# Edge-window fetch: wider indirect loads over the whole edge list, and a new layout of the window buffers inside the relation-weight storage

A Trainium2 kernel in raw Bass, reviewed for correctness before it was run.

## The reference

~~~python
import numpy as np
import jax
import jax.numpy as jnp
def _softmax(x, axis=-1):
    return jax.nn.softmax(x, axis=axis)
def _gelu(x):
    return jax.nn.gelu(x, approximate=True)
def _silu(x):
    return jax.nn.silu(x)
def _sigmoid(x):
    return jax.nn.sigmoid(x)
def _layernorm(x, axis=-1, eps=1e-05):
    m = jnp.mean(x, axis=axis, keepdims=True)
    v = jnp.var(x, axis=axis, keepdims=True)
    return (x - m) / jnp.sqrt(v + eps)
def _scatter_add(tgt, idx, src, axis=0):
    return tgt.at[idx].add(src)
def _segment_sum(src, seg, n):
    return jax.ops.segment_sum(src, seg, n)
kernel_name = 'mk_gps_d1_gnn_r8_4bd44c'
def setup_inputs(seed: int=0):
    np.random.seed(seed)
    _w = jnp.asarray
    def _rec_inputs():
        import jax
        import jax.numpy as jnp
        _gk = jax.random.key(seed)
        x = -0.0003713 + 1 * jax.random.normal(jax.random.fold_in(_gk, 1), (6250, 256), jnp.float32)
        _s = jax.random.randint(jax.random.fold_in(_gk, 2), (100000,), 0, 6250, jnp.int32)
        _d = jax.random.randint(jax.random.fold_in(_gk, 3), (100000,), 0, 6250, jnp.int32)
        _loop = jnp.arange(6250, dtype=jnp.int32)
        src = jnp.concatenate([_s, _d, _loop])
        dst = jnp.concatenate([_d, _s, _loop])
        _o = jnp.argsort(dst, stable=True)
        src = src[_o]
        dst = dst[_o]
        edge_type_16 = jax.random.randint(jax.random.fold_in(_gk, 12), (206250,), 0, 16, jnp.int32)
        return (x, src, dst, edge_type_16)
    x, src, dst, edge_type_16 = _rec_inputs()
    def _L0_gnn_setup():
        import jax, jax.numpy as jnp
        import numpy as np
        NUM_NODES = 6250
        NUM_RELATIONS = 16
        HIDDEN_DIM = 256
        NUM_EDGES = 100000
        key = jax.random.key(seed)
        k_x, k_ei, k_et, k_wr, k_ws, k_b = jax.random.split(key, 6)
        x = jax.random.normal(k_x, (NUM_NODES, HIDDEN_DIM), dtype=jnp.float32)
        edge_index = jax.random.randint(k_ei, (2, NUM_EDGES), 0, NUM_NODES, dtype=jnp.int64)
        edge_type = jax.random.randint(k_et, (NUM_EDGES,), 0, NUM_RELATIONS, dtype=jnp.int64)
        lim = float(np.sqrt(6.0 / (HIDDEN_DIM + HIDDEN_DIM)))
        W_rel = jax.random.uniform(k_wr, (NUM_RELATIONS, HIDDEN_DIM, HIDDEN_DIM), minval=-lim, maxval=lim, dtype=jnp.float32)
        W_self = jax.random.uniform(k_ws, (HIDDEN_DIM, HIDDEN_DIM), minval=-lim, maxval=lim, dtype=jnp.float32)
        bias = jnp.zeros((HIDDEN_DIM,), dtype=jnp.float32)
        return {'x': x, 'edge_index': edge_index, 'edge_type': edge_type, 'W_rel': W_rel, 'W_self': W_self, 'bias': bias}
    _L0_gnn_all = _L0_gnn_setup()
    _L0_gnn_in = {k: v for k, v in _L0_gnn_all.items() if k in ('W_rel', 'W_self', 'bias')}
    del _L0_gnn_all
    def _L0_mix_setup():
        import math
        import jax, jax.numpy as jnp
        import numpy as np
        EPS_DIV = 1e-07
        EPS_NORM = 1e-12
        def _l2_normalize(x, axis):
            n = jnp.sqrt(jnp.sum(x * x, axis=axis, keepdims=True))
            return x / jnp.maximum(n, EPS_NORM)
        key = jax.random.key(seed)
        ks = jax.random.split(key, 5)
        b, N, C = (8, 512, 256)
        x = jax.random.normal(ks[0], (b, N, C), dtype=jnp.float32)
        W_qkv = jax.random.normal(ks[1], (C, 3 * C), dtype=jnp.float32) * (1.0 / math.sqrt(C))
        b_qkv = jax.random.normal(ks[2], (3 * C,), dtype=jnp.float32) * 0.02
        W_out = jax.random.normal(ks[3], (C, C), dtype=jnp.float32) * (1.0 / math.sqrt(C))
        b_out = jax.random.normal(ks[4], (C,), dtype=jnp.float32) * 0.02
        return {'x': x, 'W_qkv': W_qkv, 'b_qkv': b_qkv, 'W_out': W_out, 'b_out': b_out}
    _L0_mix_all = _L0_mix_setup()
    _L0_mix_in = {k: v for k, v in _L0_mix_all.items() if k in ('W_qkv', 'b_qkv', 'W_out', 'b_out')}
    del _L0_mix_all
    def _L0_ffn_setup():
        import jax, jax.numpy as jnp
        import numpy as np
        B, A = (512, 8)
        IN, OUT = (256, 256)
        SH1, SH2 = (256, 128)
        EH1, EH2 = (128, 64)
        E, TOPK = (4, 2)
        def _shared_mlp(x, W1, b1, W2, b2, W3, b3):
            h = jax.nn.relu(x @ W1 + b1)
            h = jax.nn.relu(h @ W2 + b2)
            return h @ W3 + b3
        def _experts_mlp(x, eW1, eb1, eW2, eb2, eW3, eb3):
            h = jax.nn.relu(jnp.einsum('baf,efh->ebah', x, eW1) + eb1[:, None, None, :])
            h = jax.nn.relu(jnp.einsum('ebah,ehg->ebag', h, eW2) + eb2[:, None, None, :])
            o = jnp.einsum('ebag,ego->ebao', h, eW3) + eb3[:, None, None, :]
            return jnp.moveaxis(o, 0, -1)
        key = jax.random.key(seed)
        ks = jax.random.split(key, 16)
        s = 0.05
        return {'x': jax.random.normal(ks[0], (B, A, IN), jnp.float32), 'sW1': jax.random.normal(ks[1], (IN, SH1), jnp.float32) * s, 'sb1': jnp.zeros((SH1,), jnp.float32), 'sW2': jax.random.normal(ks[2], (SH1, SH2), jnp.float32) * s, 'sb2': jnp.zeros((SH2,), jnp.float32), 'sW3': jax.random.normal(ks[3], (SH2, OUT), jnp.float32) * s, 'sb3': jnp.zeros((OUT,), jnp.float32), 'eW1': jax.random.normal(ks[4], (E, IN, EH1), jnp.float32) * s, 'eb1': jnp.zeros((E, EH1), jnp.float32), 'eW2': jax.random.normal(ks[5], (E, EH1, EH2), jnp.float32) * s, 'eb2': jnp.zeros((E, EH2), jnp.float32), 'eW3': jax.random.normal(ks[6], (E, EH2, OUT), jnp.float32) * s, 'eb3': jnp.zeros((E, OUT), jnp.float32), 'gW': jax.random.normal(ks[7], (IN, E), jnp.float32) * s, 'gb': jnp.zeros((E,), jnp.float32)}
    _L0_ffn_all = _L0_ffn_setup()
    _L0_ffn_in = {k: v for k, v in _L0_ffn_all.items() if k in ('sW1', 'sb1', 'sW2', 'sb2', 'sW3', 'sb3', 'eW1', 'eb1', 'eW2', 'eb2', 'eW3', 'eb3', 'gW', 'gb')}
    del _L0_ffn_all
    return {'x': x, 'src': src, 'dst': dst, 'edge_type_16': edge_type_16, 'L0_gnn_W_rel': _L0_gnn_in['W_rel'], 'L0_gnn_W_self': _L0_gnn_in['W_self'], 'L0_gnn_bias': _L0_gnn_in['bias'], 'L0_mix_W_qkv': _L0_mix_in['W_qkv'], 'L0_mix_b_qkv': _L0_mix_in['b_qkv'], 'L0_mix_W_out': _L0_mix_in['W_out'], 'L0_mix_b_out': _L0_mix_in['b_out'], 'L0_ffn_sW1': _L0_ffn_in['sW1'], 'L0_ffn_sb1': _L0_ffn_in['sb1'], 'L0_ffn_sW2': _L0_ffn_in['sW2'], 'L0_ffn_sb2': _L0_ffn_in['sb2'], 'L0_ffn_sW3': _L0_ffn_in['sW3'], 'L0_ffn_sb3': _L0_ffn_in['sb3'], 'L0_ffn_eW1': _L0_ffn_in['eW1'], 'L0_ffn_eb1': _L0_ffn_in['eb1'], 'L0_ffn_eW2': _L0_ffn_in['eW2'], 'L0_ffn_eb2': _L0_ffn_in['eb2'], 'L0_ffn_eW3': _L0_ffn_in['eW3'], 'L0_ffn_eb3': _L0_ffn_in['eb3'], 'L0_ffn_gW': _L0_ffn_in['gW'], 'L0_ffn_gb': _L0_ffn_in['gb']}
def reference(x, src, dst, edge_type_16, L0_gnn_W_rel, L0_gnn_W_self, L0_gnn_bias, L0_mix_W_qkv, L0_mix_b_qkv, L0_mix_W_out, L0_mix_b_out, L0_ffn_sW1, L0_ffn_sb1, L0_ffn_sW2, L0_ffn_sb2, L0_ffn_sW3, L0_ffn_sb3, L0_ffn_eW1, L0_ffn_eb1, L0_ffn_eW2, L0_ffn_eb2, L0_ffn_eW3, L0_ffn_eb3, L0_ffn_gW, L0_ffn_gb):
    import jax
    import jax.numpy as jnp
    def _L0_gnn_ref(x, edge_index, edge_type, W_rel, W_self, bias):
        import jax, jax.numpy as jnp
        import numpy as np
        NUM_NODES = 6250
        NUM_RELATIONS = 16
        HIDDEN_DIM = 256
        NUM_EDGES = 100000
        xw = jnp.einsum('nd,rdh->nrh', x, W_rel)
        src = edge_index[0]
        dst = edge_index[1]
        messages = xw[src, edge_type]
        agg = jax.ops.segment_sum(messages, dst, num_segments=NUM_NODES)
        out = agg + x @ W_self + bias
        return jax.nn.relu(out)
    def _L0_mix_ref(x, W_qkv, b_qkv, W_out, b_out):
        import math
        import jax, jax.numpy as jnp
        import numpy as np
        EPS_DIV = 1e-07
        EPS_NORM = 1e-12
        def _l2_normalize(x, axis):
            n = jnp.sqrt(jnp.sum(x * x, axis=axis, keepdims=True))
            return x / jnp.maximum(n, EPS_NORM)
        b, N, C = x.shape
        qkv = x @ W_qkv + b_qkv
        q, k, v = jnp.split(qkv, 3, axis=2)
        q = q - jnp.mean(q, axis=2, keepdims=True)
        k = k - jnp.mean(k, axis=2, keepdims=True)
        q2 = q * q
        k2 = k * k
        q2s = jnp.sum(q2, axis=2, keepdims=True)
        k2s = jnp.sum(k2, axis=2, keepdims=True)
        k2 = _l2_normalize(k2 / (k2s + EPS_DIV), axis=-2)
        q2 = _l2_normalize(q2 / (q2s + EPS_DIV), axis=-1)
        kv = jnp.einsum('bnc,bnd->bcd', k2, v)
        t2 = jnp.einsum('bnc,bcd->bnd', q2, kv) / math.sqrt(N)
        attn = v + t2
        return attn @ W_out + b_out
    def _L0_ffn_ref(x, sW1, sb1, sW2, sb2, sW3, sb3, eW1, eb1, eW2, eb2, eW3, eb3, gW, gb):
        import jax, jax.numpy as jnp
        import numpy as np
        B, A = (512, 8)
        IN, OUT = (256, 256)
        SH1, SH2 = (256, 128)
        EH1, EH2 = (128, 64)
        E, TOPK = (4, 2)
        def _shared_mlp(x, W1, b1, W2, b2, W3, b3):
            h = jax.nn.relu(x @ W1 + b1)
            h = jax.nn.relu(h @ W2 + b2)
            return h @ W3 + b3
        def _experts_mlp(x, eW1, eb1, eW2, eb2, eW3, eb3):
            h = jax.nn.relu(jnp.einsum('baf,efh->ebah', x, eW1) + eb1[:, None, None, :])
            h = jax.nn.relu(jnp.einsum('ebah,ehg->ebag', h, eW2) + eb2[:, None, None, :])
            o = jnp.einsum('ebag,ego->ebao', h, eW3) + eb3[:, None, None, :]
            return jnp.moveaxis(o, 0, -1)
        all_out = _experts_mlp(x, eW1, eb1, eW2, eb2, eW3, eb3)
        shared = _shared_mlp(x, sW1, sb1, sW2, sb2, sW3, sb3)
        gates = jax.nn.softmax(x @ gW + gb, axis=-1)
        topv, topi = jax.lax.top_k(gates, TOPK)
        topw = jax.nn.softmax(topv, axis=-1)
        sel = jnp.take_along_axis(all_out, topi[:, :, None, :], axis=-1)
        gated = jnp.sum(sel * topw[:, :, None, :], axis=-1)
        return shared + gated
    edge_index = jnp.stack([src, dst])
    xn = _layernorm(x, axis=-1)
    x = x + _L0_gnn_ref(xn, edge_index, edge_type_16, L0_gnn_W_rel, L0_gnn_W_self, L0_gnn_bias) + _L0_mix_ref(xn[None], L0_mix_W_qkv, L0_mix_b_qkv, L0_mix_W_out, L0_mix_b_out)[0]
    x = x + _L0_ffn_ref(_layernorm(x, axis=-1)[None], L0_ffn_sW1, L0_ffn_sb1, L0_ffn_sW2, L0_ffn_sb2, L0_ffn_sW3, L0_ffn_sb3, L0_ffn_eW1, L0_ffn_eb1, L0_ffn_eW2, L0_ffn_eb2, L0_ffn_eW3, L0_ffn_eb3, L0_ffn_gW, L0_ffn_gb)[0]
    return x
_drawn_inputs = setup_inputs
def setup_inputs(seed=0):
    import zlib
    import numpy as np
    out = dict(_drawn_inputs(seed))
    spreads = {'L0_gnn_bias': (0.0, 0.491),
     'L0_ffn_sb1': (0.0, 2.0),
     'L0_ffn_sb2': (0.0, 0.8),
     'L0_ffn_sb3': (0.0, 0.367),
     'L0_ffn_eb1': (0.0, 0.8),
     'L0_ffn_eb2': (0.0, 0.8),
     'L0_ffn_eb3': (0.0, 0.516),
     'L0_ffn_gb': (0.0, 0.8)}
    factors = {'L0_mix_b_out': 8.0,
     'L0_ffn_eW1': 5.64,
     'L0_ffn_eW2': 4.906,
     'L0_ffn_eW3': 3.939,
     'L0_ffn_gW': 3.75,
     'L0_ffn_sW1': 3.101}
    for name, (base, spread) in spreads.items():
        noise = np.random.default_rng([zlib.crc32(name.encode()), seed]).standard_normal(out[name].shape)
        drawn = base * np.exp(spread * noise) if base else spread * noise
        out[name] = jnp.asarray(drawn.astype(out[name].dtype))
    for name, factor in factors.items():
        out[name] = (out[name] * factor).astype(out[name].dtype)
    return out
~~~

## The kernel before

This version passed the check below.

Parts that the change does not touch are left out, as marked.

~~~python
from contextlib import ExitStack
from math import ceil, floor, sqrt
import numpy as np
import concourse.bass as bass
from concourse import mybir
from concourse.alu_op_type import AluOpType as ALU
F32 = mybir.dt.float32
F16 = mybir.dt.float16
I32 = mybir.dt.int32
ACT = mybir.ActivationFunctionType
AX = mybir.AxisListType
P = 128
D = 256
H = D // P
R = 16
N = 6250
E = 206250
T = -(-N // P)
TAIL = N - (T - 1) * P
NP = T * P
GN = 128
GT = P // GN
NG = T * GT
PAIRS = GN * R
DEG = E / N
FWD, BWD = 18, 17
BLOCKS = FWD + BWD
CAP = BLOCKS * P
HALF = FWD * P
HALVES = 2 * T
MASKED = HALF - 5 * P
FAR = 2.0 ** 20
TB = GT * BLOCKS
BANK_N = 32
ROWS, ROW = 110, E // 110
EPAD = E + CAP
PADDST = 8191
PAD_EDGES = ceil((NP - N) * DEG)
SCALE = 64.0
EPS_LN, EPS_DIV, EPS_NORM = 1e-5, 1e-7, 1e-12
Z = 4.3
CH = 7
XBUFS = TBUFS = 4
NEB = -(-E // P)
RH = R // 4
REL_LOADS = H * R // RH
MS = 3
L1 = 1 + -(-(T - 1) // MS)
PS = 3
J2 = (T - L1) // 2
EX, EH1, EH2 = 4, 128, 64
BIAS = 4 * D + EX
POST_C = 16 + P * H + 1 + P
RB = 5
OH = 12
U_AT = 3
AHEAD = 8
MSLOT = TB // MS
PSLOT = 2 * TB // PS
PE_AT = ((0, 1, 3, 10, 12, 17), (0, 9, 10, 16, 18, 21), (0, 9, 10, 16, 18, 21))
ACT_AT = ((1, 2, 5, 5, 7, 8, 13), (2, 9, 11, 12, 13, 14, 19), (2, 9, 11, 12, 13, 14, 19))
DVE_AT = ((0, 2, 4, 6, 8, 10, 14, 18), (1, 4, 10, 11, 14, 16, 20, 22), (1, 4, 10, 11, 14, 16, 20, 22))
PE_AT_0 = ((5, 11, 13, 18, 20, 22),) + PE_AT[1:]
ACT_AT_0 = ((7, 11, 13, 13, 14, 15, 21),) + ACT_AT[1:]
DVE_AT_0 = ((6, 9, 13, 13, 15, 18, 21, 22),) + DVE_AT[1:]
def reach(b):
    lo = floor(P * b / DEG - Z * sqrt((DEG - 1) * P * b / DEG) / DEG)
    hi = ceil(P * (b + 1) / DEG + Z * sqrt((DEG - 1) * P * (b + 1) / DEG) / DEG) + 1
    return max(lo, 0), min(hi, GN)
GP_FWD, GP_BWD = 0, FWD + 1
GP_HALF = GN // 8
def windows():
    out = [reach(b) for b in range(FWD)]
    for b in range(BWD):
        lo, hi = reach(BWD - 1 - b)
        out.append((GN - hi, GN - lo))
    for first, base in ((GP_FWD, 0), (GP_BWD, GN // 2)):
# ... lines 78 to 81 left out
WIN = windows()
W16_ACT_AT = (12, 14)
WMAX = max(hi - lo for lo, hi in WIN) * R
QUARTERS = GN // BANK_N
IN_QUARTER = [[b for b, (lo, hi) in enumerate(WIN) if lo < (q + 1) * BANK_N and hi > q * BANK_N]
              for q in range(QUARTERS)]
FIRST = [bs[0] for bs in IN_QUARTER]
LAST = [bs[-1] for bs in IN_QUARTER]
assert FIRST[2] > LAST[0] + 1 and FIRST[3] > LAST[1] + 1 and FIRST[0] == 0 and LAST[3] == TB - 1
def build(nc, x, src, dst, etype, w_rel, w_self, g_bias, w_qkv, b_qkv, w_out, b_out, s_w1, s_b1,
          s_w2, s_b2, s_w3, s_b3, e_w1, e_b1, e_w2, e_b2, e_w3, e_b3, g_w, g_b,
          c_ident, c_iota, c_group, c_post, c_pad, out):
    ctx = ExitStack()
    with ctx:
        def sb(name, shape, dt=F32):
            return ctx.enter_context(nc.sbuf_tensor(name, shape, dt))
        def sem(name):
            return ctx.enter_context(nc.semaphore(name))
        table = nc.dram_tensor("table", (NP, 2 * D), F16).ap()
        sums_t = nc.dram_tensor("sums_t", (2 * NG * PAIRS, 2 * D), F16).ap()
        sums_d = nc.dram_tensor("sums_d", (NG * PAIRS, D), F32).ap()
        xnt_d = nc.dram_tensor("xnt_d", (T, P, 2 * D), F16).ap()
        q2nt_d = nc.dram_tensor("q2nt_d", (T, P, D), F32).ap()
        u_d = nc.dram_tensor("u_d", (T, P, D), F32).ap()
        src_p = nc.dram_tensor("src_p", (EPAD,), I32).ap()
        dst_p = nc.dram_tensor("dst_p", (EPAD,), I32).ap()
        typ_p = nc.dram_tensor("typ_p", (EPAD,), I32).ap()
# ... lines 109 to 136 left out
        b2_col = sb("b2_col", [P, 1 + H])
        idx_t = sb("idx_t", [P, NG + GT, BLOCKS], I32)
        key_t = sb("key_t", [P, NG + GT, BLOCKS])
        hot_v = sb("hot_v", [P, BLOCKS])
        idx_now = sb("idx_now", [P, 2, TB], I32)
        key_now = sb("key_now", [P, TB])
        ring = sb("ring", [P, TB, 2 * D], F16)
        hot = sb("hot", [P, OH, WMAX], F16)
        s_hi = sb("s_hi", [P, H, R, P], F16)
        s_lo = sb("s_lo", [P, H, R, P], F16)
        xnt_g = sb("xnt_g", [P, 2, H, P], F16)
        x_g = sb("x_g", [P, D])
        u_g = sb("u_g", [P, D])
        work = sb("work", [P, 20, D])
        (xn_m, xnt_m, k2, k2n, k4, q2, q4, q2n, q2nt, k2n_sum, k4_sum) = (work[:, j, :] for j in range(11))
        xnt_m = xnt_m.bitcast(F16)
        xn_m = (xn_m, work[:, 13, :], work[:, 14, :])
        tab_m = work[:, 11, :].bitcast(F16)
        (u_p, q2nt_p, x1, xn2, xn2t, h2, h2g, o_p) = (work[:, j, :] for j in range(8))
        h1 = work[:, 12:15, :].rearrange("p a (b n) -> p (a b) n", n=P)
        h2s = work[:, 15, 0:P]
        stat = sb("stat", [P, 32])
        gate = sb("gate", [P, 96])
        w5t = sb("w5t", [EX + 1, P])
        ring_f = ring[:, :, :].rearrange("p a b -> p (a b)").bitcast(F32)
        def chunk(flat, width):
            return flat.rearrange("p (a b) -> p a b", b=width)
        xc = [chunk(ring_f[:, j * CH * D:(j + 1) * CH * D], D) for j in range(XBUFS)]
        ring_h = ring[:, :, :].rearrange("p a b -> p (a b)")
        s_h, s_h2 = (own[:, :, :, :].rearrange("p a b c -> p (a b c)") for own in (s_hi, s_lo))
        work_h = work[:, 12:12 + CH, :].rearrange("p a b -> p (a b)").bitcast(F16)
        tabc = [chunk(own, 2 * D) for own in (ring_h[:, 2 * XBUFS * CH * D:2 * (XBUFS + 1) * CH * D],
                                              s_h[:, 0:2 * CH * D], s_h2[:, 0:2 * CH * D], work_h)]
        work_f = work[:, :, :].rearrange("p a b -> p (a b)")
        rows = work_f[0:ROWS, 0:ROW].bitcast(I32)
        steps = hot[:, :, :].rearrange("p a b -> p (a b)")[0:ROWS, 0:ROW]
        assert ROW <= 12 * D and (XBUFS + 1) * CH <= TB
        wr_f = wr[:, :, :, :, :].rearrange("p a b c d -> p (a b c d)").bitcast(F32)
        src_g, dst_g, typ_g = (wr_f[0:HALVES, j * HALF:(j + 1) * HALF].bitcast(I32) for j in range(3))
        key_g, srcf_g = (wr_f[0:HALVES, j * HALF:(j + 1) * HALF] for j in (3, 4))
        places = wr_f[:, 5 * HALF:5 * HALF + HALF - MASKED]
        wstage = (work[:, 12:12 + RH, :], work[:, 12 + RH:12 + 2 * RH, :])
        st = sb("st", [P, CH, 6])
        mv = sb("mv", [P, 2, CH, 2])
        rstd = sb("rstd", [P, 2, CH])
        heads = sb("heads", [P, 1], I32)
        ec = sb("ec", [P, 8])
        ei = sb("ei", [P, 2], I32)
        rfb = sb("rfb", [ROWS, HALVES])
        half_c = sb("half_c", [P, 8])
        win = sb("win", [P, 4, FWD])
        bad = sb("bad", [P, 4])
        wvt_s = work[:, 2:4, :]
        wo_s = work[:, 4:6, :]
        wq_s = work[:, 6:12, :].rearrange("p (h c) d -> p h (c d)", h=H)
        bv_col = sb("bv_col", [P, H])
        bvb = sb("bvb", [P, H, P])
        bvo_b = sb("bvo_b", [P, D])
        pcol = sb("pcol", [P, 8])
        carrier = sb("carrier", [P, 1])
        flag = sb("flag", [1, 1], I32)
        flag_f = sb("flag_f", [1, 1])
        gp_i = sb("gp_i", [P, 5], I32)
        gp_f = sb("gp_f", [P, 3])
        gp_rows = ring[:, 0, :]
        gp_was, gp_new = ring_f[:, D:2 * D], ring_f[:, 2 * D:3 * D]
        gp_same = ring[:, 3, 0:P]
        gp_earlier = ring_f[:, 4 * D:4 * D + P]
        gp_keys = ring_f[:, 4 * D + P:5 * D]
        gp_parts = ring[:, 6:8, :]
        gp_left = ring_f[:, 8 * D:9 * D]
        banks = [ctx.enter_context(nc.psum_tensor(f"bank{i}", [P, 512], F32)) for i in range(8)]
        GB = banks[4]
        B5, B6, B7 = banks[5:8]
        names = """search_in consts_in x_in0 x_in1 x_in2 x_in3 weights_in mixing_in bias_in rel_in0 rel_in1 pad_made edges_pad
            rows_in next_in tail_in order_done ln_done sd_ready xn_ready hi_ready lo_ready tab_out0 tab_out1 tab_out2 tab_out3 rf_ready rf_wide
            row_ready row_got start_ready spans_ready places_made edges_got edges_kf srcf_ready turned turned_k turned_s prep_dve
            prep_act rel_lo mixw_pe idx_ready keys_ready hot_ready blocks_used hi_done lo_done w_done xg_in
            u_half u_ready u_out bias_parts batches bad_ready flag_sum flag_ready gp_clear gp_in0 gp_in1 gp_in2
            gp_key gp_wide gp_made gp_got gp_sum gp_new gp_out gp_row_in gp_row_made gp_row_out gp_done dve_g
            m_qtc m_q_out m_qt m_q2 m_q4 m_nb m_q2n m_sum m_in m_turned m_xnt m_xnt_out m_k m_k2 m_k2n m_k4
            m_used m_xn m_xh w16_ready w16_hi w16_lo mix_dve mix_act mix_pe p_in p_sd p_mix p_x1 p_ln p_xn2 p_xt
            p_xtc p_log p_h1s p_h1e p_h1 p_max p_exp p_gmax p_exp2 p_w5 p_wt p_wtc p_wb p_l2 p_h2 p_h2g p_l3
            p_out out_done dve_c dve_c2 dve_p dve_m""".split()
        s = {n: sem(n) for n in names}
        x_in, tab_out, rel_in = ([s[f"{n}{buf}"] for buf in range(k)]
                                 for n, k in (("x_in", XBUFS), ("tab_out", TBUFS), ("rel_in", 2)))
        got = [sem(f"got{i}") for i in range(TB // RB)]
        block = ctx.enter_context(nc.Block())
        def chunk_rows(c):
            return slice(c * CH * P, (c + 1) * CH * P)
        def turned_part(k):
            return [(o, (4 * k, min(4, n - 4 * k))) for o, n in enumerate((FWD, BWD))]
        NC_P = T // CH
        STORES = [len(range(buf, NC_P, TBUFS)) for buf in range(TBUFS)]
        LAST_P, LAST_J = divmod(N - (NC_P - 1) * CH * P, CH)
        SPRAY = LAST_P // 16 * 16
        LAST_X = (NC_P - 1) % XBUFS
        assert NC_P == 7 and T % CH == 0 and 96 <= SPRAY < LAST_P < P and LAST_J
        ENDING = BWD * P - PAD_EDGES
        @block.sync
        def _(sp):
            sp.dma_start(ident[:, :], c_ident).then_inc(s["search_in"], 16)
            sp.dma_start(group_c[:, :], c_group).then_inc(s["search_in"], 16)
            sp.dma_start(rows, dst.rearrange("(r c) -> r c", c=ROW)).then_inc(s["rows_in"], 16)
            def ln_in(c):
                own, first = xc[c % XBUFS], c * CH * P
                if c < NC_P - 1:
                    sp.dma_start(own, x[first:first + CH * P, :].rearrange("(p j) d -> p j d", j=CH))\
                      .then_inc(x_in[c % XBUFS], 16)
                    return
                sp.wait_ge(s["pad_made"], 1)
                for p0, p1 in ((0, SPRAY), (SPRAY, LAST_P)):
                    sp.dma_start(own[p0:p1, :, :], x[first + p0 * CH:first + p1 * CH, :]
                                 .rearrange("(p j) d -> p j d", j=CH)).then_inc(x_in[c % XBUFS], 16)
                sp.dma_start(own[LAST_P:LAST_P + 1, 0:LAST_J, :],
                             x[first + LAST_P * CH:N, :].rearrange("(p j) d -> p j d", p=1))\
                  .then_inc(x_in[c % XBUFS], 16)
            def ln_out(c):
                sp.wait_ge(s["lo_ready"], c + 1)
                if c + XBUFS < NC_P:
                    ln_in(c + XBUFS)
                sp.dma_start(table[c * CH * P:(c + 1) * CH * P, :].rearrange("(p j) d -> p j d", j=CH),
                             tabc[c % TBUFS]).then_inc(tab_out[c % TBUFS], 16)
            ln_in(0)
            ln_in(1)
            with nc.allow_non_contiguous_dma(reason="the first edge of each row"):
                sp.dma_start(heads[0:ROWS - 1, :], dst.rearrange("(r c) -> r c", c=ROW)[1:ROWS, 0:1])\
                  .then_inc(s["next_in"], 16)
            for k, (own, full) in enumerate(((dst_g, dst), (src_g, src), (typ_g, etype))):
                sp.dma_start(own[HALVES - 1:HALVES, 0:ENDING], full[E - ENDING:E].rearrange("(a c) -> a c", a=1))\
                  .then_inc(s["tail_in"], 16)
                sp.dma_start(own[HALVES - 1:HALVES, ENDING:HALF], c_pad[k:k + 1, 0:HALF - ENDING])\
                  .then_inc(s["tail_in"], 16)
            ln_in(2)
# ... lines 272 to 301 left out
            def g_load(t, m_now):
# ... lines 303 to 305 left out
                sp.dma_start(xnt_g[:, :, :, :].rearrange("p w h n -> p (w h n)"),
                             xnt_d[bass.ds(t, 1), :, :].rearrange("o p d -> (o p) d"))\
                  .then_inc(s["xg_in"], 16)
                if isinstance(t, int) and t == T - 1:
                    sp.dma_start(x_g[0:TAIL, :], x[(T - 1) * P:N, :]).then_inc(s["xg_in"], 16)
                else:
# ... lines 312 to 359 left out
            def p_load(p, stored):
                if not isinstance(p, int) or p:
                    sp.wait_ge(s["p_x1"], p)
                sp.dma_start(q2nt_p, q2nt_d[bass.ds(p, 1), :, :].rearrange("o p d -> (o p) d"))\
                  .then_inc(s["p_in"], 16)
                if isinstance(p, int) and p == T - 1:
                    return
                sp.wait_ge(s["u_out"], stored * 16)
                sp.dma_start(u_p, u_d[bass.ds(p, 1), :, :].rearrange("o p d -> (o p) d"))\
                  .then_inc(s["p_in"], 16)
            def p_store(p):
                sp.wait_ge(s["p_out"], p + 1)
                if isinstance(p, int) and p == T - 1:
                    sp.dma_start(out[(T - 1) * P:N, :], o_p[0:TAIL, :]).then_inc(s["out_done"], 16)
                else:
# ... lines 375 to 389 left out
                    g_store(t + 1)
            p_load(0, L1)
            sp_g_and_p(0)
            with sp.Fori(1, J2 - 1) as j:
                sp_g_and_p(j)
            sp_g_and_p(J2 - 1)
            p_store(T - 1)
            sp.wait_ge(s["out_done"], T * 16)
            for buf in range(TBUFS):
                sp.wait_ge(tab_out[buf], STORES[buf] * 16)
        @block.gpsimd
        def _(pool):
            pool.memset(ones[:, :], 1.0).then_inc(s["idx_ready"], 1)
            pool.memset(zeros[:, :], 0.0).then_inc(s["idx_ready"], 1)
            pool.memset(hot_v[:, :], 1.0).then_inc(s["idx_ready"], 1)
            pool.memset(idx_t[:, NG:NG + GT, :], 0)
            pool.memset(bad[:, :], 0.0).then_inc(s["idx_ready"], 1)
            pool.memset(gate[:, :], 1.0).then_inc(s["idx_ready"], 1)
            pool.memset(eps_ln[:, :], EPS_LN).then_inc(s["idx_ready"], 1)
            pool.iota(places, [[1, HALF - MASKED]], base=MASKED, channel_multiplier=0,
                      allow_small_or_imprecise_dtypes=True).then_inc(s["places_made"], 1)
            pool.iota(iota16[:, :], [[1, PAIRS]], base=0, channel_multiplier=0,
                      allow_small_or_imprecise_dtypes=True).then_inc(s["consts_in"], 1)
            def ln_pool(c):
                own = tabc[c % TBUFS]
                pool.wait_ge(s["hi_ready"], c + 1)
                pool.tensor_tensor(own[:, :, D:2 * D], xc[c % XBUFS], own[:, :, 0:D], ALU.subtract)\
                    .then_inc(s["lo_ready"], 1)
            pool.wait_ge(s["row_ready"], 1)
            pool.indirect_dma_start(key_g[:, 0:ROW].bitcast(I32), None,
                                    dst.rearrange("(r c) -> r c", c=ROW),
                                    bass.IndirectOffsetOnAxis(ap=ei[0:HALVES, 0:1], axis=0),
                                    bounds_check=ROWS - 1, oob_is_err=False).then_inc(s["row_got"], 16)
            ln_pool(0)
            pool.wait_ge(s["tail_in"], 6 * 16)
            pool.wait_ge(s["start_ready"], 1)
            for full, own in ((dst, dst_g), (src, src_g), (etype, typ_g)):
                pool.indirect_dma_start(own, None, full[0:E // HALF * HALF].rearrange("(r c) -> r c", c=HALF),
                                        bass.IndirectOffsetOnAxis(ap=ei[0:HALVES, 1:2], axis=1),
                                        bounds_check=E - HALF, oob_is_err=False).then_inc(s["edges_got"], 16)
            for c in range(1, NC_P):
                ln_pool(c)
            pool.wait_ge(s["turned_s"], 5)
            for buf in range(TBUFS):
                pool.wait_ge(tab_out[buf], STORES[buf] * 16)
            def indices(t, parity):
                pool.tensor_copy(idx_now[:, parity, :],
                                 idx_t[:, bass.ds(GT * t, GT), :].rearrange("p g b -> p (g b)"))\
                    .then_inc(s["idx_ready"], 1)
            def gather(t, parity, own):
                pool.wait_ge(s["idx_ready"], t + 7)
                for b in range(TB):
                    if b == FWD:
                        if not isinstance(t, int) or t:
                            for r in range(TB // RB):
                                pool.wait_ge(got[r], t * (RB * 16))
                        indices(t + 1, 1 - parity)
                    if b % RB == 0 and (not isinstance(t, int) or t):
                        pool.wait_ge(s["blocks_used"], (t - 1) * TB + b + RB)
                        pool.sem_inc(s["batches"], 1)
                    pool.indirect_dma_start(ring[:, b, :], None, own,
                                            bass.IndirectOffsetOnAxis(ap=idx_now[:, parity, b:b + 1], axis=0),
                                            oob_is_err=False)\
                        .then_inc(got[b // RB], 16)
            def gather_all(own):
                indices(0, 0)
                gather(0, 0, own)
                with pool.Fori(0, T // 2) as k:
                    gather(2 * k + 1, 1, own)
                    gather(2 * k + 2, 0, own)
            pool.wait_ge(s["flag_ready"], 1)
            general = pool.value_load(flag[0:1, 0:1])
            with pool.If(general > 0):
                for k, (full, own) in enumerate(((dst_p, dst), (src_p, src), (typ_p, etype))):
                    pool.dma_start(full[0:E].rearrange("(r c) -> r c", c=ROW),
                                   own.rearrange("(r c) -> r c", c=ROW)).then_inc(s["edges_pad"], 16)
                    pool.dma_start(full[E:EPAD].rearrange("(r c) -> r c", c=P),
                                   c_pad[k, :].rearrange("(r c) -> r c", c=P)).then_inc(s["edges_pad"], 16)
                pool.wait_ge(s["edges_pad"], 96)
# ... lines 469 to 472 left out
                with pool.Fori(0, NEB) as k:
                    for j, full in enumerate((src_p, dst_p, typ_p)):
                        pool.dma_start(gp_i[:, j:j + 1], full[bass.ds(k * P, P)].rearrange("(p a) -> p a", a=1))\
                            .then_inc(s[f"gp_in{j}"], 16)
                    pool.wait_ge(s["gp_key"], k + 1)
                    pool.sem_inc(s["batches"], 1)
                    pool.indirect_dma_start(gp_rows, None, table[:, :],
                                            bass.IndirectOffsetOnAxis(ap=gp_i[:, 0:1], axis=0),
                                            bounds_check=NP - 1, oob_is_err=False).then_inc(s["gp_got"], 16)
                    pool.indirect_dma_start(gp_was, None, sums_d[:, :],
                                            bass.IndirectOffsetOnAxis(ap=gp_i[:, 3:4], axis=0),
                                            bounds_check=NG * PAIRS - 1, oob_is_err=False).then_inc(s["gp_got"], 16)
                    pool.wait_ge(s["gp_new"], k + 1)
                    pool.sem_inc(s["batches"], 1)
                    pool.indirect_dma_start(sums_d[:, :], bass.IndirectOffsetOnAxis(ap=gp_i[:, 4:5], axis=0), gp_new,
                                            None, bounds_check=NG * PAIRS - 1, oob_is_err=False)\
                        .then_inc(s["gp_out"], 16)
                    pool.wait_ge(s["gp_out"], k * 16 + 16)
# ... lines 491 to 516 left out
        def _(act):
# ... lines 518 to 548 left out
            for c in range(4, NC_P):
                ln_sd(c)
                ln_hi(c - 1)
            act.wait_ge(s["edges_got"], 48)
            act.activation(srcf_g, src_g, ACT.Copy).then_inc(s["srcf_ready"], 1)
            ln_hi(NC_P - 1)
            for k in range(5):
# ... lines 556 to 569 left out
            def hi_part(t, q):
                n0 = q * BANK_N
                act.wait_ge(s["blocks_used"], t * TB + LAST[q] + 1)
                if q == 0 and (not isinstance(t, int) or t):
                    act.wait_ge(s["w_done"], t)
                for h in range(H):
# ... lines 576 to 603 left out
            M_AT = {1: "xt", 3: "sq", 7: "k4", 10: "qt"}
            def w16_act(k):
# ... lines 606 to 609 left out
                act.activation(parts[:, 2, :, :], own[:, :, :], ACT.Copy).then_inc(s["w16_hi"], 1)
            def g_and_m(t, ms, weights=False):
                for b in range(TB):
                    if weights and b in W16_ACT_AT:
                        w16_act(W16_ACT_AT.index(b))
                    if b < MS * MSLOT and b % MSLOT in M_AT and ms[b // MSLOT] is not None:
                        m_act(ms[b // MSLOT], M_AT[b % MSLOT])
                    if b in LAST:
# ... lines 618 to 656 left out
            STEPS = ["sd", "xt", "exp", "h1s", "exp2", "h1e", "h2"]
# ... lines 658 to 673 left out
        def _(dve):
# ... lines 675 to 694 left out
            def ln_scale(c):
# ... lines 696 to 702 left out
                ins.then_inc(s["xn_ready"], 1)
            hv = slice(0, HALVES)
            first_col = group_c[hv, 2 * BLOCKS:2 * BLOCKS + 1]
            is_bwd, anchor, base_node, shift, span = (half_c[hv, j:j + 1] for j in range(5))
            dve.wait_ge(s["rows_in"], 16)
            dve.tensor_copy(rfb[:, :], rows[:, 0:1].to_broadcast([ROWS, HALVES])).then_inc(s["rf_ready"], 1)
            dve.wait_ge(s["search_in"], 32)
            dve.wait_ge(s["idx_ready"], 6)
            link(dve.tensor_scalar(is_bwd, first_col, float(T * GN), None, ALU.is_ge))
            link(dve.scalar_tensor_tensor(anchor, is_bwd, float(-(T - 1) * GN), first_col, ALU.mult, ALU.add))
            link(dve.scalar_tensor_tensor(base_node, is_bwd, float(-T * GN), first_col, ALU.mult, ALU.add))
            link(dve.tensor_scalar(shift, ident[hv, HALVES - 1:HALVES], float(PAD_EDGES), None, ALU.mult))
            link(dve.scalar_tensor_tensor(shift, is_bwd, float(-BWD * P), shift, ALU.mult, ALU.add))
            dve.wait_ge(s["rf_wide"], 1)
            link(dve.tensor_scalar(rfb[hv, hv], banks[0][hv, hv], anchor, None, ALU.is_lt, ALU.add,
                                   accum_out=ec[hv, 1:2]))
            link(dve.tensor_scalar(rfb[hv, 0:ROWS - HALVES], banks[0][hv, HALVES:ROWS], anchor, None, ALU.is_lt,
                                   ALU.add, accum_out=ec[hv, 2:3]))
            link(dve.tensor_tensor(ec[hv, 3:4], ec[hv, 1:2], ec[hv, 2:3], ALU.add))
# ... lines 722 to 726 left out
            dve.wait_ge(s["row_got"], 16)
            row_f = srcf_g[:, 0:ROW]
            link(dve.tensor_copy(row_f, key_g[:, 0:ROW].bitcast(I32)))
            link(dve.tensor_scalar(key_g[:, 0:ROW], row_f, anchor, None, ALU.is_lt, ALU.add,
                                   accum_out=ec[hv, 5:6]))
            link(dve.scalar_tensor_tensor(ec[hv, 6:7], ec[hv, 4:5], float(ROW), ec[hv, 5:6], ALU.mult, ALU.add))
            dve.tensor_scalar(ei[hv, 1:2], ec[hv, 6:7], shift, 0.0, ALU.add, ALU.max)\
                .then_inc(s["start_ready"], 1)
            ln_stats(2)
            ln_scale(1)
            dve.wait_ge(s["next_in"], 16)
            link(dve.memset(steps[:, ROW - 1:ROW], 0.0))
            link(dve.tensor_tensor(steps[:, 0:ROW - 1], rows[:, 1:ROW], rows[:, 0:ROW - 1], ALU.subtract))
            link(dve.tensor_tensor(steps[0:ROWS - 1, ROW - 1:ROW], heads[0:ROWS - 1, :],
                                   rows[0:ROWS - 1, ROW - 1:ROW], ALU.subtract))
            link(dve.tensor_reduce(ec[0:ROWS, 0:1], steps, AX.X, ALU.min))
            dve.tensor_scalar(bad[0:ROWS, 0:1], ec[0:ROWS, 0:1], 0.0, None, ALU.is_lt).then_inc(s["order_done"], 1)
# ... lines 744 to 747 left out
            for j, (fwd, bwd, none) in enumerate(((fwd_lo, bwd_lo, -FAR), (fwd_hi, bwd_hi, FAR))):
                link(dve.tensor_tensor(win[hv, 2 + j, 0:BWD], bwd, fwd[:, 0:BWD], ALU.subtract))
                link(dve.scalar_tensor_tensor(win[hv, j, 0:BWD], win[hv, 2 + j, 0:BWD], is_bwd, fwd[:, 0:BWD],
                                              ALU.mult, ALU.add))
                link(dve.scalar_tensor_tensor(win[hv, j, BWD:FWD], is_bwd, none, fwd[:, BWD:FWD], ALU.mult, ALU.add))
            dve.wait_ge(s["lo_ready"], LAST_X + 1)
            dve.memset(xc[LAST_X][96:P, :, :], 0.0).then_inc(s["pad_made"], 1)
# ... lines 755 to 758 left out
            link(dve.tensor_tensor(half_c[0:T, 5:7], banks[7][0:T, 0:2], ec[0:T, 4:6], ALU.subtract))
            link(dve.scalar_tensor_tensor(half_c[0:T, 7:8], half_c[0:T, 5:6], float(ROW), half_c[0:T, 6:7], ALU.mult,
                                          ALU.add))
            link(dve.tensor_scalar(half_c[0:T, 7:8], half_c[0:T, 7:8], float(-BWD * P), None, ALU.add))
            link(dve.scalar_tensor_tensor(half_c[0:T, 4:5], ident[0:T, T - 1:T], float(PAD_EDGES), half_c[0:T, 7:8],
                                          ALU.mult, ALU.add))
            link(dve.tensor_scalar(bad[0:T, 2:3], half_c[0:T, 4:5], float(MASKED), None, ALU.is_lt))
            link(dve.tensor_scalar(bad[0:T, 3:4], half_c[0:T, 4:5], float(HALF), None, ALU.is_gt))
            dve.wait_ge(s["places_made"], 1)
            link(dve.tensor_scalar(places[hv, :], places[hv, :], span, FAR, ALU.is_ge, ALU.mult))
            ln_stats(5)
            ln_scale(4)
            ln_stats(6)
            ln_scale(5)
            ln_scale(6)
            dve.wait_ge(s["edges_got"], 48)
            rel = dst_g.bitcast(F32)
            link(dve.tensor_scalar(rel, dst_g, base_node, None, ALU.subtract))
            link(dve.scalar_tensor_tensor(key_g, rel, float(R), typ_g, ALU.mult, ALU.add))
            dve.tensor_tensor(key_g[:, MASKED:HALF], key_g[:, MASKED:HALF], places[hv, :], ALU.add)\
                .then_inc(s["edges_kf"], 1)
            in_block = rel.rearrange("p (b c) -> p b c", c=P)
# ... lines 781 to 888 left out
            NM = 6
            def m_dve(m, step, k=0, mask=False):
                inside = post_c[:, 16 + P * H:17 + P * H] if mask else ones[:, 0:1]
                later = not isinstance(m, int) or m > 0
# ... lines 893 to 927 left out
            M_AT = {1: "xt", 2: "xn", 4: "k", 9: "sum"}
            WEIGHTS_AT = [0, 1, 2, 3, 4, 5, 6, 7, 8, 9, 11, 12, 14, 15, 16]
            def g_and_m(t, ms, u_late=True, weights=False):
                for b in range(TB):
                    next_hot(t, b)
                    if b == U_AT and u_late:
                        u_part(t - 1)
                    if weights and b in WEIGHTS_AT:
                        weights_dve(WEIGHTS_AT.index(b))
                    if b < MS * MSLOT and b % MSLOT in M_AT and ms[b // MSLOT] is not None:
                        m = ms[b // MSLOT]
                        if M_AT[b % MSLOT] != "xn":
                            m_dve(m, M_AT[b % MSLOT], mask=isinstance(m, int) and m == T - 1)
                        elif not isinstance(m, int) or m < T - 1:
                            m_dve(m + 1, "xn", (b // MSLOT + 1) % MS)
                    if weights and b == (MS - 1) * MSLOT - 1:
                        m_dve(0, "xn", MS - 1)
                    if b - 1 in LAST:
# ... lines 946 to 949 left out
            with dve.If(general > 0):
                with dve.Fori(0, NEB) as k:
                    NL = 6
# ... lines 953 to 974 left out
                with dve.Fori(0, NG * PAIRS // P) as k:
                    NR = 3
# ... lines 977 to 995 left out
            dve.nop().then_inc(s["prep_dve"], 1)
            g_and_m(0, (None, None, 0), u_late=False, weights=True)
            g_and_m(1, (1, 2, 3))
            with dve.Fori(2, L1 - 1) as t:
# ... lines 1000 to 1020 left out
            NPC = 16
# ... lines 1022 to 1026 left out
            def p_dve(p, step):
                if step == "x1":
                    pchain["n"] = 0
                    dve.wait_ge(s["p_mix"], p + 1)
                    if isinstance(p, int) and p == T - 1:
                        dve.wait_ge(s["u_ready"], T)
                        dve.tensor_tensor(x1, B5[:, 0:D], u_g[:, :], ALU.add).then_inc(s["p_x1"], 1)
# ... lines 1034 to 1088 left out
            STEPS = ["x1", "xn2", "max", "gate", "gate2", "wt", "h2g", "out"]
            def g_and_p(t, half, p0, at=DVE_AT, u_late=True):
                for b in range(TB):
                    slot = half * TB + b
                    next_hot(t, b)
                    if b == U_AT and u_late:
                        u_part(t - 1)
                    for k, a in enumerate(at[slot // PSLOT] if slot < PS * PSLOT else ()):
# ... lines 1097 to 1100 left out
                lo_part(t, QUARTERS - 1)
            g_and_p(L1, 0, 0, DVE_AT_0, u_late=False)
            g_and_p(L1 + 1, 1, 0, DVE_AT_0)
            with dve.Fori(1, J2) as j:
# ... lines 1105 to 1107 left out
            for k in STEPS:
                p_dve(T - 1, k)
            assert pchain["n"] == NPC
        @block.tensor
        def _(pe):
            mm = nc.tensor.matmul
            pe.wait_ge(s["search_in"], 32)
            pe.wait_ge(s["rf_ready"], 1)
            mm(banks[0][0:HALVES, 0:ROWS], rfb[:, 0:HALVES], ident[0:ROWS, 0:ROWS], start=True, stop=True)\
                .then_inc(s["rf_wide"], 1)
            pe.wait_ge(s["start_ready"], 1)
            mm(banks[7][0:T, 0:2], ident[0:HALVES, T:HALVES], ec[0:HALVES, 4:6], start=True, stop=True)\
                .then_inc(s["spans_ready"], 1)
            def turn(k, source, bank):
                for j in range(min(4, FWD - 4 * k)):
                    b = 4 * k + j
                    last = nc.tensor.transpose(bank[:, j * P:j * P + HALVES], source[:, b * P:(b + 1) * P],
                                               ident[0:HALVES, 0:HALVES])
                last.then_inc(s["turned"], 1)
            pe.wait_ge(s["srcf_ready"], 1)
            for k in range(5):
                turn(k, srcf_g, banks[k])
            pe.wait_ge(s["edges_kf"], 1)
            for k in range(5):
                if 5 + k >= 8:
                    pe.wait_ge(s["turned_s"], 5 + k - 8 + 1)
                turn(k, key_g, banks[(5 + k) % 8])
            pe.wait_ge(s["bad_ready"], 1)
            pe.wait_ge(s["idx_ready"], 6)
# ... lines 1137 to 1165 left out
            def agg(t, b):
# ... lines 1167 to 1174 left out
                for q in range(QUARTERS):
# ... lines 1176 to 1178 left out
                    for h in range(H):
                        for part in range(2):
                            last = mm(banks[2 * (q % 2) + h][:, (l - q * BANK_N) * R:(r - q * BANK_N) * R],
                                      ring[:, b, part * D + h * P:part * D + (h + 1) * P],
                                      hot[:, b % OH, (l - lo) * R:(r - lo) * R],
                                      start=(b == FIRST[q] and part == 0), stop=True, skip_group_check=True)
                last.then_inc(s["blocks_used"], 1)
            def relations(t):
                pe.wait_ge(s["xg_in"], (t + 1) * 32)
                if not isinstance(t, int) or t:
                    pe.wait_ge(s["u_ready"], t)
                mm(GB[:, :], ones16[:, :], bias16[:, 2 * D:4 * D], start=True, stop=False)
                for h in range(H):
                    for w, part in ((0, 0), (1, 0), (2, 1)):
                        mm(GB[:, :], xnt_g[:, part, h, :], wown16[:, w, h, :], start=False, stop=False)
                for h in range(H):
                    pe.wait_ge(s["hi_done"], (QUARTERS * t + 3) * H + h + 1)
# ... lines 1196 to 1234 left out
            M_AT = {0: "xt", 2: "kq", 8: "sum", 10: "qt"}
            def g_and_m(t, ms, before=True, weights=False):
                for b in range(TB):
                    agg(t, b)
# ... lines 1239 to 1334 left out
            STEPS = ["mix", "xt", "l1", "wt", "l2", "l3"]
# ... lines 1336 to 1353 left out
_INS = ["x", "src", "dst", "edge_type_16", "L0_gnn_W_rel", "L0_gnn_W_self", "L0_gnn_bias", "L0_mix_W_qkv",
# ... lines 1355 to 1357 left out
def consts():
    ident = np.eye(P, dtype=np.float32)
    iota = np.tile(np.arange(PAIRS, dtype=np.float16), (P, 1))
# ... lines 1361 to 1374 left out
def kernel(**inputs):
# ... lines 1376 to 1379 left out
    for name, a in [(n, inputs[n]) for n in _INS] + list(consts().items()):
        a = np.ascontiguousarray(a)
        arrays[name] = a
        args.append(nc.dram_tensor(name, a.shape, mybir.dt.from_np(a.dtype), kind="ExternalInput").ap())
    args.append(nc.dram_tensor("out", (N, D), F32, kind="ExternalOutput").ap())
# ... lines 1385 to 1388 left out
~~~

## The change

The fetch of each half-tile's edge window now views the whole edge list as rows of `FETCH` = 2750, a divisor of E. The indirect DMA's source therefore covers all 206250 edges instead of the first 89·2304. To fit the wider rows in the `wr` storage, the five old windows become four `FETCH`-wide ones: source, destination, type and float source. The key is computed in place over the types, and `places` follows at column 4·`FETCH`. The last backward half still falls out of bounds, so it keeps the tail that SP loads directly.

~~~diff
--- before.py
+++ after.py
@@ -32,8 +32,9 @@
 FAR = 2.0 ** 20
 TB = GT * BLOCKS
 BANK_N = 32
 ROWS, ROW = 110, E // 110
+FETCH = E // 75
 EPAD = E + CAP
 PADDST = 8191
 PAD_EDGES = ceil((NP - N) * DEG)
 SCALE = 64.0
@@ -171,11 +172,12 @@
         rows = work_f[0:ROWS, 0:ROW].bitcast(I32)
         steps = hot[:, :, :].rearrange("p a b -> p (a b)")[0:ROWS, 0:ROW]
         assert ROW <= 12 * D and (XBUFS + 1) * CH <= TB
         wr_f = wr[:, :, :, :, :].rearrange("p a b c d -> p (a b c d)").bitcast(F32)
-        src_g, dst_g, typ_g = (wr_f[0:HALVES, j * HALF:(j + 1) * HALF].bitcast(I32) for j in range(3))
-        key_g, srcf_g = (wr_f[0:HALVES, j * HALF:(j + 1) * HALF] for j in (3, 4))
-        places = wr_f[:, 5 * HALF:5 * HALF + HALF - MASKED]
+        src_w, dst_w, typ_w, srcf_w = (wr_f[0:HALVES, j * FETCH:(j + 1) * FETCH] for j in range(4))
+        src_g, dst_g, typ_g = (own[:, 0:HALF].bitcast(I32) for own in (src_w, dst_w, typ_w))
+        key_g, srcf_g = typ_w[:, 0:HALF], srcf_w[:, 0:HALF]
+        places = wr_f[:, 4 * FETCH:4 * FETCH + HALF - MASKED]
         wstage = (work[:, 12:12 + RH, :], work[:, 12 + RH:12 + 2 * RH, :])
         st = sb("st", [P, CH, 6])
         mv = sb("mv", [P, 2, CH, 2])
         rstd = sb("rstd", [P, 2, CH])
@@ -231,8 +233,9 @@
         STORES = [len(range(buf, NC_P, TBUFS)) for buf in range(TBUFS)]
         LAST_P, LAST_J = divmod(N - (NC_P - 1) * CH * P, CH)
         SPRAY = LAST_P // 16 * 16
         LAST_X = (NC_P - 1) % XBUFS
+        assert HALF <= FETCH and ROW <= FETCH and E % FETCH == 0 and E - BWD * P + PAD_EDGES > E - FETCH
         assert NC_P == 7 and T % CH == 0 and 96 <= SPRAY < LAST_P < P and LAST_J
         ENDING = BWD * P - PAD_EDGES
         @block.sync
         def _(sp):
@@ -422,12 +425,12 @@
                                     bounds_check=ROWS - 1, oob_is_err=False).then_inc(s["row_got"], 16)
             ln_pool(0)
             pool.wait_ge(s["tail_in"], 6 * 16)
             pool.wait_ge(s["start_ready"], 1)
-            for full, own in ((dst, dst_g), (src, src_g), (etype, typ_g)):
-                pool.indirect_dma_start(own, None, full[0:E // HALF * HALF].rearrange("(r c) -> r c", c=HALF),
+            for full, own in ((dst, dst_w), (src, src_w), (etype, typ_w)):
+                pool.indirect_dma_start(own.bitcast(I32), None, full.rearrange("(r c) -> r c", c=FETCH),
                                         bass.IndirectOffsetOnAxis(ap=ei[0:HALVES, 1:2], axis=1),
-                                        bounds_check=E - HALF, oob_is_err=False).then_inc(s["edges_got"], 16)
+                                        bounds_check=E - FETCH, oob_is_err=False).then_inc(s["edges_got"], 16)
             for c in range(1, NC_P):
                 ln_pool(c)
             pool.wait_ge(s["turned_s"], 5)
             for buf in range(TBUFS):
~~~

## The check

The check is the build for the chip, then a run in the instruction-level simulator with its race detector on. The run must end, and the outputs must be finite and agree with the reference within bounds. The ways it can end:

A. it passes
B. a data race: two accesses to the same memory (SBUF, PSUM or DRAM) that nothing orders, a PSUM bank conflict among them
C. a semaphore race: a wait that different increments can meet, or an increment or clear that is not ordered with a wait and can change what the wait sees
D. deadlock or hang: instructions wait on each other for ever, whether the build finds the cycle, the simulator stops, or the run times out
E. NaN or inf turns up in an output or on the way
F. wrong values: finite, but they differ from the reference by more than the check allows
G. a read of memory that was never written or still holds another tile's data, or an access out of bounds
H. the build refuses the kernel: no space, an operand or instruction that the hardware rules do not allow, or a check of the builder such as low-precision accumulation
I. the chip stops the program with an error

## The review, before the run

**Space.** The old layout ended at 5·2304 + 640 = 12160 fp32 columns and built. The new one ends at 4·2750 + 640 = 11640, so it fits. 206250 / 75 = 2750 is exact, and `HALF` = 2304 and `ROW` = 1875 both fit in `FETCH`.

**Bounds of the fetch.** The limit is now E − 2750. Half 97, the last backward half, starts at E − 2176 + 726 = E − 1450, so it is skipped as the new assert demands. Half 48, the last forward one, starts near E − 3498 with a spread of about 58, so it is still fetched. The backward half of tile 47 starts near 200576, so it is fetched too. Columns 2304 to 2749 are only overrun and no shown reader touches them.

**In-place key.** `scalar_tensor_tensor(key_g, rel, float(R), typ_g, ...)` now writes the bytes it reads, element for element at the same width. That is safe. The PE reads `key_g` only after `edges_kf`.

**Float source window.** DVE uses `row_f` in `srcf_g` before `start_ready`. ACT writes `srcf_g` after `edges_got` reaches 48, which Pool's fetches reach only after `start_ready`. That is ordered. Three fetches still give 48.

**Fetch of types over old key scratch.** Pool waits for `start_ready`, which DVE raises after its last use of `key_g` as scratch. That is ordered.

**Type window against key scratch: the least trusted place.** `key_g` and `typ_g` are now the same columns, and `key_g` has an early life as the landing place of the row search.
- SP writes partition 97 of `typ_g`: `own[HALVES - 1:HALVES, 0:ENDING]` fills columns 0 to 1449, and the `c_pad` DMA fills 1450 to 2303. Both are issued after `ln_in(0)`, `ln_in(1)` and the `heads` load, and none of these waits for anything.
- Pool writes `key_g[:, 0:ROW].bitcast(I32)` on partitions 0 to 97, columns 0 to 1874, after only `pool.wait_ge(s["row_ready"], 1)`.
- DVE then reads that region in `tensor_copy(row_f, ...)` and writes it in `tensor_scalar(key_g[:, 0:ROW], row_f, anchor, ...)` after `row_got`.

The shared bytes are partition 97, columns 0 to 1874. The only shown wait on the tail loads is `pool.wait_ge(s["tail_in"], 6 * 16)`, and it stands after the row fetch has been issued. `row_ready` descends from `rows_in`, `search_in`, `idx_ready` and the PE's `rf_wide`. None of these includes the tail loads. The Trainium skill's DMA page says nothing orders two DMAs except a wait on the first one's completion semaphore, so issue order is no help. Before the change, `key_g` had its own slot, so no order was needed.

DVE lines 722 to 726 are hidden and could hold a wait on `tail_in`. The hidden text is unchanged, and the earlier layout gave no reason for one.

**Values, if no detector spoke.** In the likely timing the tail lands first and is then lost. For half 97, `anchor` is 49·128 = 6272, above every real node. The comparison therefore leaves 1.0 in columns 0 to 1874, covering all 1450 real edges of that half. The later type fetch skips this partition. Read as int32, 1.0 is 1065353216, so the keys match no pair and the last nodes lose messages. The values would be finite and wrong. If the tail lands last, it could corrupt the search for half 97 instead.

**Semaphores.** No count changed. No new waits or loops were added, so a hang is unlikely.

The unordered pair comes early in the run, before any output exists, so the race detector should speak before the comparison does.

Chances: A 6%, B 82%, C 1%, D 1%, E 1%, F 6%, G 1%, H 2%, I 0%.

Forecast: B

## The result

The version failed with a data race.

~~~text
RaceCondition: Single-core race (core 0)
WRITE(wr) without proper synchronization with prior op WRITE(wr) that updates tail_in to 80, but this WRITE only waited on tail_in >= 0. Both are SDMA packets (numbered per (queue, engine) ring, over the whole run, in the order their producers registered them): prior is packets on HWDGE queue of SP (qSPDynamicHW) engines 0 (#10 on engine 0); current is packets on SWDGE queue 0 (qPoolDynamic) engines 0,1,2,3,4,5,6,7,8,9,10,11,12,13 (#0 on engine 0): different DMA queues, and nothing but a waited semaphore orders packets across queues. Remedy: wait the earlier DMA's semaphore before issuing the  [cut]
Prior Instruction I-62 :  SP DMACopy out=[dt.int32@wr_set+1197436:[[12288, 1], [1, 1450]]] in=[dt.int32@edge_type_16_set+204800:[[1450, 1], [1, 1450]]] queue=qSPDynamicHW mode=Copy oob_is_err=True cce_op=AluOpType.bypass single_packet=False ant_dge_precooked=True  update:S[tail_in]+=16
Current Instruction I-455 :  PL DMACopy out=[dt.int32@wr_set+5500:[[12288, 98], [1, 1875]]] in=[dt.int32@dst_set:[[1875, 110], [1, 1875]], dt.int32@ei_set:[[2, 98], [1, 1]], R[Pool_val_109_453]] queue=qPoolDynamic mode=Copy oob_is_err=False cce_op=AluOpType.bypass single_packet=False ant_dge_precooked=False  update:S[row_got]+=16
~~~

## The repair

A later version passed the same check. Against the failing version:

~~~diff
--- before.py
+++ after.py
@@ -413,19 +413,19 @@
                       allow_small_or_imprecise_dtypes=True).then_inc(s["places_made"], 1)
             pool.iota(iota16[:, :], [[1, PAIRS]], base=0, channel_multiplier=0,
                       allow_small_or_imprecise_dtypes=True).then_inc(s["consts_in"], 1)
             def ln_pool(c):
                 own = tabc[c % TBUFS]
                 pool.wait_ge(s["hi_ready"], c + 1)
                 pool.tensor_tensor(own[:, :, D:2 * D], xc[c % XBUFS], own[:, :, 0:D], ALU.subtract)\
                     .then_inc(s["lo_ready"], 1)
             pool.wait_ge(s["row_ready"], 1)
-            pool.indirect_dma_start(key_g[:, 0:ROW].bitcast(I32), None,
+            pool.indirect_dma_start(srcf_g[:, 0:ROW].bitcast(I32), None,
                                     dst.rearrange("(r c) -> r c", c=ROW),
                                     bass.IndirectOffsetOnAxis(ap=ei[0:HALVES, 0:1], axis=0),
                                     bounds_check=ROWS - 1, oob_is_err=False).then_inc(s["row_got"], 16)
             ln_pool(0)
             pool.wait_ge(s["tail_in"], 6 * 16)
             pool.wait_ge(s["start_ready"], 1)
             for full, own in ((dst, dst_w), (src, src_w), (etype, typ_w)):
                 pool.indirect_dma_start(own.bitcast(I32), None, full.rearrange("(r c) -> r c", c=FETCH),
                                         bass.IndirectOffsetOnAxis(ap=ei[0:HALVES, 1:2], axis=1),
@@ -723,20 +723,20 @@
                                    ALU.add, accum_out=ec[hv, 2:3]))
             link(dve.tensor_tensor(ec[hv, 3:4], ec[hv, 1:2], ec[hv, 2:3], ALU.add))
             link(dve.tensor_scalar(ec[hv, 4:5], ec[hv, 3:4], -1.0, 0.0, ALU.add, ALU.max))
             dve.tensor_copy(ei[hv, 0:1], ec[hv, 4:5]).then_inc(s["row_ready"], 1)
             ln_stats(0)
             ln_stats(1)
             ln_scale(0)
             dve.wait_ge(s["row_got"], 16)
             row_f = srcf_g[:, 0:ROW]
-            link(dve.tensor_copy(row_f, key_g[:, 0:ROW].bitcast(I32)))
-            link(dve.tensor_scalar(key_g[:, 0:ROW], row_f, anchor, None, ALU.is_lt, ALU.add,
+            link(dve.tensor_copy(row_f, row_f.bitcast(I32)))
+            link(dve.tensor_scalar(row_f, row_f, anchor, None, ALU.is_lt, ALU.add,
                                    accum_out=ec[hv, 5:6]))
             link(dve.scalar_tensor_tensor(ec[hv, 6:7], ec[hv, 4:5], float(ROW), ec[hv, 5:6], ALU.mult, ALU.add))
             dve.tensor_scalar(ei[hv, 1:2], ec[hv, 6:7], shift, 0.0, ALU.add, ALU.max)\
                 .then_inc(s["start_ready"], 1)
             ln_stats(2)
             ln_scale(1)
             dve.wait_ge(s["next_in"], 16)
             link(dve.memset(steps[:, ROW - 1:ROW], 0.0))
             link(dve.tensor_tensor(steps[:, 0:ROW - 1], rows[:, 1:ROW], rows[:, 0:ROW - 1], ALU.subtract))
~~~

## Which parts matter

Each of these was run through the same check:

- only the part of the repair at lines 422 to 422 (from `pool.indirect_dma_start(key_g[:, 0:ROW].bitcast(I32), None,`) of the failing version: failed with a data race ("RaceCondition: Single-core race (core 0) / READ(wr) without proper synchronization with prior op WRITE(wr) that updates tail_in to 80, but this READ only waited on tail_in >= 0. The prior op is SDMA packets on HWDGE queue of SP (qSPDynamicHW) engines 0 (#10 on engine 0). / Prior Instruction I-62 :  SP DMACopy out=[dt.int32@wr_set+1197436:[[12288, 1], [1, 1450]]] in=[dt.int32@edge_type_16_set+204800:[[1450, 1], [1, 1450]]] queue=qSPDynamicHW mode=Copy oob_is_err=True cce_op=AluOpType.bypass single_packet=False ant_dge_precooked=True  update:S[tail_in]+=16")
- only the part of the repair at lines 732 to 733 (from `link(dve.tensor_copy(row_f, key_g[:, 0:ROW].bitcast(I32)))`) of the failing version: failed with a data race, as before

## Why

**The fault.** The change gives one piece of SBUF two jobs.

The new layout has `key_g, srcf_g = typ_w[:, 0:HALF], srcf_w[:, 0:HALF]`, while `typ_g` is also `typ_w[:, 0:HALF]`. Before, `key_g` was slot 3 and `typ_g` slot 2 of the same storage.

For the late key computation, sharing is sound: the key is computed element for element over the types. But `key_g` also has an earlier use, as the landing place of the row search. At that time `typ_g` already belongs to SP's tail loads.

**The two writers.**
- SP runs `sp.dma_start(own[HALVES - 1:HALVES, 0:ENDING], ...)` for `dst_g`, `src_g` and `typ_g`, each followed by a `c_pad` load. Each load adds 16 to `tail_in`. The fifth of the six is the type tail, which brings `tail_in` to 80, the value in the message.
- Pool runs `pool.indirect_dma_start(key_g[:, 0:ROW].bitcast(I32), None,` after only `pool.wait_ge(s["row_ready"], 1)`. Its wait for `6 * 16` on `tail_in` comes later, before the edge fetches.

**The arithmetic.** The tool gives the prior write as `wr_set+1197436`. With 12288 columns per partition, 97·12288 = 1191936. The remainder is 5500 = 2·2750, the start of `typ_w`, on partition 97.

The current write is `wr_set+5500` over 98 partitions and 1875 columns. It contains all 1450 columns of the type tail. The prior write's source offset 204800 is E − 1450, so this is the tail of the edge types.

The text "only waited on tail_in >= 0" shows that no chain reaching Pool at that point includes the tail loads.

**The repair.** The line at 422 makes the row fetch land in `srcf_g`, a window that no tail load writes. The lines at 732 and 733 make DVE convert and compare in place in `row_f`, which lies in the same window. DVE still waits for `row_got`. ACT rewrites `srcf_g` only after `edges_got` reaches 48, which follows `start_ready`.

Both parts are needed, as the runs show:
- With only the line at 422, DVE still reads `key_g`. The run fails with an unordered READ(wr) against the same type tail load.
- With only the lines at 732 and 733, the fetch still lands on the types. The run fails with a data race, as before.

This is a cure, because the early use leaves the types' memory. A `tail_in` wait moved ahead of the row fetch should order the reported pair, but it would not be a repair (not run). The fetch, and then DVE's 0/1 results, would overwrite partition 97's types. The wide type fetch would not bring them back: that half's start, 204800, exceeds the bound E − 2750 = 203500, so it is skipped.

**Not involved.** `FETCH`, the wider source view and the new `bounds_check` stay in the passing version. So do the place of `places` and the late sharing of `key_g` with `typ_g`.

**Not settled.** No run shows the values the failing version would produce. The contents of `c_group` and `c_pad` are not printed, so the exact `anchor` of half 97 is an inference.

## On a chip

It would most likely do harm: the Trainium skill's DMA page says only a wait on the first DMA's completion semaphore orders two DMAs, and SP's tail load and Pool's row fetch have no such wait between them. By the code, if the tail lands first, as its early issue makes likely, partition 97 loses its edge types, and the last nodes would then get wrong finite sums unless a check in the lines left out catches it. No chip run is shown.

## The review in hindsight

The review was right, and it named the exact pair the tool reported. The deciding step was to treat `key_g` and `typ_g` as the same columns and list the early writers, among them SP's tail loads on partition 97, and Pool's row fetch after `row_ready` alone. It then followed `row_ready` back through `rows_in`, `search_in`, `idx_ready` and `rf_wide` and found no tail load in the chain. It also noticed that the wait on `tail_in` stands after the fetch has been issued.

One side remark was loose: "If the tail lands last, it could corrupt the search for half 97 instead." Edge types run from 0 to 15. With the anchor the review worked out, 6272, those 1450 columns count as below it whether they hold types or node numbers, so they would not change the count. Only the pad columns 1450 to 1874 are open, since their contents are not printed. The forecast did not depend on this.

## What to carry to other kernels

When two buffers are merged to save space, list every use of both over the whole kernel, including early scratch uses and loads that fill a single partition. Showing that the late, intended overlap is safe says nothing about an earlier one. A wait that orders two writers is not enough if the earlier data must survive; moving the scratch use to a buffer that is free at that time can avoid both. Check then that every reader and writer of the scratch moved with it, and that the new buffer's other uses are ordered against it.
